# A change to a kernel

A Trainium2 kernel in raw Bass. Each change is traced through the code before it is run; then its result is given, and at the end why.

## The inputs

From the reference program:

~~~python
kernel_name = 'mk_seq_preln_d1_jaxref_r4_775e1c'
~~~

The reference program's inputs, by name, type and shape:

~~~text
L0_attn_x: float32 [16, 512, 256]
L0_attn_alpha: float32 []
L0_attn_Wq: float32 [256, 256]
L0_attn_bq: float32 [256]
L0_attn_Wk: float32 [256, 256]
L0_attn_bk: float32 [256]
L0_attn_Wv: float32 [256, 256]
L0_attn_bv: float32 [256]
L0_attn_W_o: float32 [16, 16, 16]
L0_attn_Wfc: float32 [256, 256]
L0_attn_bfc: float32 [256]
L0_ffn_W1: float32 [8, 256, 512]
L0_ffn_b1: float32 [8, 512]
L0_ffn_W3: float32 [8, 256, 512]
L0_ffn_b3: float32 [8, 512]
L0_ffn_W2: float32 [8, 512, 256]
L0_ffn_b2: float32 [8, 256]
L0_ffn_Wg: float32 [256, 8]
L0_ffn_bg: float32 [8]
L0_ffn_Wf: float32 [256, 256]
L0_ffn_bf: float32 [256]
~~~

## The kernel

This version passes the check below. Parts that the changes do not touch are left out, as marked.

~~~python
import numpy as np
import concourse.bass as bass
from concourse import mybir
from contextlib import ExitStack
F32 = mybir.dt.float32
F16 = mybir.dt.float16
BF16 = mybir.dt.bfloat16
I32 = mybir.dt.int32
U32 = mybir.dt.uint32
U16 = mybir.dt.uint16
ALU = mybir.AluOpType
ACT = mybir.ActivationFunctionType
AX = mybir.AxisListType
P = 128
B, S, D, H, HD = 16, 512, 256, 16, 16
MAX_W, MIN_W = 120, 24
HALF_MAX = MAX_W // 2
NT = S // P
NC = D // P
PAIRS = H // 2
Q = 64
NK = S // Q
ROUNDS = 2 * NK
WIN = Q + 2 * HALF_MAX
MAX_LEAD = 3
VALUE_LAG = 2
# ... lines 27 to 39 stand in the diff
BOUND = 1.01 * float(np.sqrt(D * P))
W_TINY = 2.0 ** -30
X_SCALE = 2.0 ** 10
# ... lines 43 to 48 left out
N_MATS, MAT = 3, NC * HID
assert MAT == KC * D
def window(k):
    lo, hi = max(0, Q * k - HALF_MAX), min(S, Q * k + Q + HALF_MAX)
    return lo, hi, lo - (Q * k - HALF_MAX)
def exists(b):
    return 0 <= b < B
def wait(eng, sem, value):
# ... lines 57 to 67 stand in the diff
             7: ("R", -2, 0), 9: ("QK", 3, 1), 10: ("G", -1, 0), 11: ("G", -1, 1), 12: ("QK", 3, 2), 13: ("M", 1, 0),
             14: ("G", -1, 2), 15: ("QK", 3, 3)}
def shared_bank_jobs():
# ... lines 71 to 84 left out
def filled(eng, s_full, stage, b, k):
    if exists(b):
        bank, _, value = job(stage, b, k)
        eng.wait_ge(s_full[bank], value)
def taken(eng, s_free, stage, b, k):
    if exists(b):
        bank, _, value = job(stage, b, k)
        eng.wait_ge(s_free[bank], value)
# ... lines 93 to 98 left out
def loaded_expert(i):
    return (i + 1) // 2 if i % 2 and 0 <= (i + 1) // 2 < NE else None
def split_expert(i):
# ... lines 102 to 111 stand in the diff
            return ctx.enter_context(nc.sbuf_tensor(name, shape, dt))
        def sem(name):
            return ctx.enter_context(nc.semaphore(name))
# ... lines 115 to 143 left out
        s_w2 = [sem(f"s_w2in{p}") for p in range(2)]
        s_w2f = [sem(f"s_w2fst{p}") for p in range(2)]
        s_b2c = sem("s_b2c")
        s_b2, s_b2a, s_b2p, s_id, s_wt, s_wtc, s_wf, s_wfc, s_wcc, s_bias = (
            sem(n) for n in ("s_b2", "s_b2a", "s_b2p", "s_id", "s_wt", "s_wtc", "s_wfp", "s_wfc", "s_wcc", "s_bias"))
        s_ld, s_wo, s_wz, s_mag, s_all, s_iota, s_exp, s_exped, s_wc, s_flu = (
            sem(n) for n in ("s_ld", "s_wo", "s_wz", "s_mag", "s_all", "s_iota", "s_exp", "s_exped", "s_wc", "s_flu"))
# ... lines 151 to 153 left out
        def _(sp):
# ... lines 155 to 164 left out
            for n, dst in (("bfc", keep["bfc_row"]), ("bf", keep["bf_row"])):
                sp.dma_start(dst[:], io[n].rearrange("(a n) -> a n", a=1).to_broadcast([P, D])).then_inc(s_ld, 16)
            sp.dma_start(keep["bg_row"][:], io["bg"].rearrange("(a n) -> a n", a=1).to_broadcast([P, 8])).then_inc(s_ld, 16)
            sp.dma_start(keep["wg"][:], io["Wg"].rearrange("(c p) n -> p c n", p=P)).then_inc(s_ld, 16)
            sp.dma_start(last2[:], io["x"][:, S - 2:S, :]).then_inc(s_ld, 16)
            sp.dma_start(alpha[:], io["alpha"].to_broadcast([P, 1])).then_inc(s_ld, 16)
            for k in range(2):
                sp.dma_start(first2[:, k:k + 1], io["x"][0:1, S - 2 + k, 0:1].to_broadcast([P, 1])).then_inc(s_ld, 16)
            for k, n in enumerate(("b1", "b3")):
                sp.dma_start(keep["b13"][:, k, :, :], io[n].rearrange("e (m p) -> p e m", p=P), allow_slow_non_contiguous=True).then_inc(s_ld, 16)
# ... lines 175 to 183 left out
        def _(pool):
            nc.gpsimd.iota(dist_i[:], pattern=[[1, WIN]], base=-HALF_MAX, channel_multiplier=-1).then_inc(s_iota, 1)
            for name in ("ident", "ident_bf", "ident_h"):
# ... lines 187 to 193 stand in the diff
            pool.drain()
            nc.gpsimd.affine_select(out=keep["before_bf"][:], in_=keep["ones_bf"][:], compare_op=ALU.is_gt, fill=0.0,
                                    base=0, pattern=[[1, P]], channel_multiplier=-1)
            nc.gpsimd.tensor_copy(keep["expert_row"][:], expert_i[:])
            nc.gpsimd.tensor_copy(keep["token"][:], token_i[:])
            nc.gpsimd.tensor_scalar(keep["region_row"][:], expert_i[:], float(REGION), -float(REGION), ALU.mult, ALU.add)
            for name in ("ident", "ident_bf", "ident_h"):
                last = nc.gpsimd.affine_select(out=keep[name][:], in_=keep[name][:], compare_op=ALU.not_equal, fill=1.0,
# ... lines 202 to 206 left out
            nc.gpsimd.partition_all_reduce(mag_all[:], mag[:], P, bass.bass_isa.ReduceOp.max).then_inc(s_all, 1)
            pool.wait_ge(s_flu, 1)
            nc.gpsimd.partition_all_reduce(fluct_all[:], fluct[:], P, bass.bass_isa.ReduceOp.add).then_inc(s_all, 1)
        @block.scalar
        def _(act):
            def load_w2(e):
                act.dma_start(w2[e % 2][:], io["W2"][e].rearrange("(c p) d -> p c d", p=P)).then_inc(s_w2[e % 2], 16)
            def sigmoid_exp(k):
                act.wait_ge(s_exp, k + 1)
                nc.scalar.activation(sg[:, 4 * k + 1:4 * k + 2], sg[:, 4 * k:4 * k + 1], ACT.Exp, scale=-1.0).then_inc(s_exped, 1)
            load_w2(0)
            load_w2(1)
            def copy_transposed(e):
                act.wait_ge(s_wt, e + 1)
                nc.scalar.activation(w2_t[e % 2][:], p_w2t[:, e % 2], ACT.Copy).then_inc(s_wtc, 1)
# ... lines 222 to 224 left out
            for e in range(NE):
# ... lines 226 to 230 left out
                nc.scalar.activation(w2f[e % 2][:], p_w2f[:, e % 2], ACT.Copy).then_inc(s_wfc, 1)
# ... lines 232 to 247 left out
            def transposes(e):
                pe.wait_ge(s_w2[e % 2], 16 * (e // 2 + 1))
                for c in range(NC):
                    for k in range(KC):
                        last = nc.tensor.transpose(p_w2t[:, e % 2, c, P * k:P * k + P], w2[e % 2][:, k, P * c:P * c + P], keep["ident"][:])
                last.then_inc(s_wt, 1)
# ... lines 254 to 280 left out
        def _(dve):
# ... lines 282 to 290 left out
            nc.vector.tensor_copy(b2_all[:], b2_t[:, :, :, None].to_broadcast([P, NC, NE, P])).then_inc(s_b2a, 1)
# ... lines 292 to 298 left out
            for k in range(2):
                last = nc.vector.tensor_reduce(out=mag[:, M_BQ + k:M_BQ + k + 1], in_=b_cols[:, NC * k:NC * k + NC],
                                               axis=AX.X, op=ALU.max, apply_absolute_value=True)
            for k in range(2):
                last = nc.vector.tensor_reduce(out=mag[:, M_EB + NE * k:M_EB + NE * k + NE], in_=keep["b13"][:, k], axis=AX.X, op=ALU.max,
                                               apply_absolute_value=True)
            last.then_inc(s_mag, 1)
            dve.wait_ge(s_b2p, 1)
            nc.vector.tensor_copy(keep["b2_rows"][:], p_w2f[:].rearrange("p a k d -> p (a k) d")).then_inc(s_b2c, 1)
# ... lines 308 to 379 left out
def build_attention(nc, io, keep):
    with ExitStack() as ctx:
        def sb(name, shape, dt=F32):
            return ctx.enter_context(nc.sbuf_tensor(name, shape, dt))
        def pb(name, shape, dt=F32):
            return ctx.enter_context(nc.psum_tensor(name, shape, dt))
        def sem(name):
            return ctx.enter_context(nc.semaphore(name))
        xt = [sb(f"x_in{p}", [P, NT, D]) for p in range(HELD)]
# ... lines 389 to 391 left out
        rows = [sb(f"rows{p}", [P, NT, ROW], F16) for p in range(3)]
# ... lines 393 to 413 left out
        gw = [sb(f"gw{j}", [P, NT]) for j in range(TOPK)]
# ... lines 415 to 419 left out
        ranks, first = sb("ranks", [P, 2, NT, NE]), [sb(f"first{j}", [P, NT]) for j in range(TOPK)]
        qs, ks, v, mx = keep["qs"], keep["ks"], keep["v"], keep["mx"]
        unscale = keep["unscale"]
        cnt_i, cnt_f = sb("cnt_i", [P, NE], I32), sb("cnt_f", [P, NE])
        first_f, fill_f = sb("first_f", [P, NE + 1]), sb("fill_f", [P, NE])
        mags, w_pow = sb("mags", [P, NE, N_MATS]), sb("w_pow", [P, NE, N_MATS])
        bound = sb("bound", [P, 2, NE])
        s_tab, s_mags, s_fill = sem("s_tab"), sem("s_mags"), sem("s_fill_first")
# ... lines 428 to 443 left out
        s_stack = [[sem(f"s_stack{gk}{p}") for p in range(2)] for gk in range(2)]
        s_mrow = sem("s_mrow")
        s_x2st, s_scat = sem("s_x2st"), [sem(f"s_scat{p}") for p in range(3)]
        s_lg, s_ge, s_ch, s_xo = sem("s_lg"), sem("s_ge"), sem("s_ch"), sem("s_xo")
        s_mv1, s_rs1, s_xn = sem("s_mv1"), sem("s_rs1"), sem("s_xn")
        s_mv2, s_rs2, s_x2n = sem("s_mv2"), sem("s_rs2"), sem("s_x2n")
        s_full = [sem(f"s_full{p}") for p in range(2)]
        s_free = [sem(f"s_free{p}") for p in range(2)]
        s_xh, s_qk = sem("s_xh"), sem("s_qk")
        s_sc, s_mx = sem("s_sc"), sem("s_mx")
        s_st, s_pr, s_pv = sem("s_st"), sem("s_pr"), sem("s_pv")
        s_placed = sem("s_placed")
        s_att, s_res, s_hi2, s_lo2 = sem("s_att"), sem("s_res"), sem("s_hi2"), sem("s_lo2")
        s_taken = sem("s_taken")
# ... lines 458 to 463 left out
        def _(sp):
# ... lines 465 to 467 left out
            def load_x(b):
                taken(sp, s_free, "D", b - HELD, 1)
                sp.dma_start(xt[b % HELD][:], io["x"][b].rearrange("(t p) d -> p t d", p=P)).then_inc(s_x[b % 2], 16)
# ... lines 471 to 542 left out
            sp.wait_ge(s_fill, 16)
        @block.gpsimd
        def _(pool):
# ... lines 546 to 554 left out
                taken(pool, s_free, "QK", b, k)
                nc.gpsimd.tensor_tensor(qk_lo[:, k, :], qf[:, k, :], qk_hi[:, k, :], ALU.subtract).then_inc(s_qk, 1)
# ... lines 557 to 569 stand in the diff
                    pool.drain()
                nc.gpsimd.tensor_tensor(pos[:], ranks[:, 0], runs[:, 0:NT, :], ALU.add)
                pool.drain()
                nc.gpsimd.tensor_copy(runs[:, 0, :], runs[:, NT, :])
                nc.gpsimd.tensor_tensor(pos[:], pos[:], keep["region_row"][:, None, :].to_broadcast([P, NT, NE]), ALU.add)
                nc.gpsimd.tensor_scalar(keep["token"][:], keep["token"][:], float(S), 0.0, ALU.add, ALU.add)
                pool.drain()
                for j in range(TOPK):
                    nc.gpsimd.tensor_tensor(pick2[:], one[j][:], pos[:], ALU.mult)
                    pool.drain()
                    for half in (4, 2):
                        nc.gpsimd.tensor_tensor(pick2[:, :, 0:half], pick2[:, :, 0:half], pick2[:, :, half:2 * half], ALU.add)
                        pool.drain()
                    nc.gpsimd.tensor_tensor(slot[:], pick2[:, :, 0], pick2[:, :, 1], ALU.add)
                    pool.drain()
                    last = nc.gpsimd.tensor_copy(slots[b % 3][:, j, :], slot[:])
# ... lines 586 to 591 stand in the diff
            def all_magnitudes(e):
                pool.wait_ge(s_wsum, e + 1)
# ... lines 594 to 597 left out
            def residual_bias(b):
                pool.wait_ge(s_xn, b + 1)
                nc.gpsimd.tensor_tensor(xt[b % HELD][:], xt[b % HELD][:], keep["bfc_row"][:, None, :].to_broadcast([P, NT, D]), ALU.add).then_inc(s_res, 1)
# ... lines 601 to 603 left out
            def low_rows(b):
                pool.wait_ge(s_hi2, b + 1)
                nc.gpsimd.tensor_tensor(rows[b % 3][:, :, D:2 * D], x2n[:], rows[b % 3][:, :, 0:D], ALU.subtract).then_inc(s_lo2, 1)
# ... lines 607 to 641 left out
            for p in range(3):
                pool.wait_ge(s_scat[p], 16 * TOPK * NT * len(range(p, B, 3)))
        @block.scalar
        def _(act):
# ... lines 646 to 651 left out
            def transposed_hi(b, c):
# ... lines 653 to 656 left out
                nc.scalar.activation(xh[b % 2][:, c, :], p_sh[:, bank, :], ACT.Copy).then_inc(s_xh, 1)
            def scaled_qk(b, k):
# ... lines 659 to 662 left out
                nc.scalar.activation(qf[:, k, :], p_sh[:, bank, :], ACT.Identity, bias=keep["qk_bias"][:, k:k + 1],
                                     scale=unscale[:, k // 2:k // 2 + 1])
                nc.scalar.activation(qk_hi[:, k, :], p_sh[:, bank, :], ACT.Identity, bias=keep["qk_bias"][:, k:k + 1],
                                     scale=unscale[:, k // 2:k // 2 + 1]).then_inc(s_free[bank], 1)
            def scaled_values(b, k):
# ... lines 668 to 671 left out
                nc.scalar.activation(v[b % 3][:, 4 * k:4 * k + 4, :, 0:HD].rearrange("p j u d -> p (j u) d"),
                                     p_sh[:, bank, :].rearrange("p (n d) -> p n d", d=HD), ACT.Copy, scale=unscale[:, 2:3]).then_inc(s_free[bank], 1)
            def exps(b, n):
                r = ROUNDS * b + n
                lo, hi, _ = window(n % NK)
                act.wait_ge(s_st, r + 1)
                wait(act, s_pv, r - 2)
                nc.scalar.activation(probs[r % 3][:, :, 0:hi - lo].rearrange("p (e s) w -> p e s w", e=2),
                                     p_exp[:, :, 0:2 * WIN].rearrange("p e (s w) -> p e s w", s=2)[:, :, :, 0:hi - lo],
                                     ACT.Exp, scale=unscale[:, 3:4]).then_inc(s_pr, 1)
            def maxima(b):
# ... lines 683 to 685 left out
                nc.scalar.activation(m_rows[:], p_sh[0:Q, bank, 0:P], ACT.Copy, scale=-1.0 / M_SCALE).then_inc(s_free[bank], 1)
            def gate_operand(b, c):
                bank, _, full = job("G", b, c)
                act.wait_ge(s_full[bank], full)
                nc.scalar.activation(xt2[:, c, :], p_sh[:, bank, :], ACT.Copy).then_inc(s_free[bank], 1)
            def high_rows(b):
                act.wait_ge(s_x2n, b + 1)
                wait(act, s_scat[b % 3], 128 * (b // 3))
                nc.scalar.activation(rows[b % 3][:, :, 0:D], x2n[:], ACT.Copy).then_inc(s_hi2, 1)
# ... lines 695 to 773 left out
        def _(dve):
# ... lines 775 to 789 left out
            def first_stats(b):
# ... lines 791 to 796 left out
                nc.vector.tensor_scalar(var1[:], mv1[:, :, 1], EPS, X_SCALE ** -2, ALU.add, ALU.mult).then_inc(s_mv1, 1)
# ... lines 798 to 805 left out
            def magnitudes(e):
                dve.wait_ge(s_magr, 16 * e + 16)
                nc.vector.tensor_reduce(out=w_sum[:], in_=w_rows[:].rearrange("p q k -> p k q"), axis=AX.X, op=ALU.max).then_inc(s_wsum, 1)
# ... lines 809 to 817 left out
            def row_max(r):
                b, gk, k = r // ROUNDS, r % ROUNDS // NK, r % NK
                lo, hi, _ = window(k)
                if r % ROUNDS == 0:
                    filled(dve, s_full, "M", b - 2, 0)
                dve.wait_ge(s_sc, r + 1)
                maxes = mx[:, b % 2, 0:Q].rearrange("p (e s k) -> p e s k", e=2, k=NK)[:, :, 2 * gk:2 * gk + 2, k]
                nc.vector.tensor_reduce(out=maxes, in_=p_max[:, :, 0:2 * WIN].rearrange("p e (s w) -> p e s w", s=2)[:, :, :, 0:hi - lo],
                                        axis=AX.X, op=ALU.max).then_inc(s_mx, 1)
# ... lines 827 to 841 left out
            def residual(b, k):
# ... lines 843 to 847 left out
                nc.vector.tensor_tensor(x2[:, 2 * k:2 * k + 2, :], p_sh[:, bank, :].rearrange("p (t d) -> p t d", t=2),
                                        xt[b % HELD][:, 2 * k:2 * k + 2, :], ALU.add).then_inc(s_free[bank], 1)
# ... lines 850 to 854 left out
            def residual_out(b):
                dve.drain()
                nc.vector.tensor_tensor(x2[:], x2[:], keep["bf_row"][:, None, :].to_broadcast([P, NT, D]), ALU.add).then_inc(s_xo, 1)
            def logits(b):
                bank, _, full = job("G", b, 2)
                dve.wait_ge(s_full[bank], full)
                nc.vector.scalar_tensor_tensor(lg[:], p_sh[:, bank, 0:NT * NE].rearrange("p (t e) -> p t e", t=NT), 1.0 / X_SCALE,
                                               keep["bg_row"][:, None, :].to_broadcast([P, NT, NE]), ALU.mult, ALU.add).then_inc(s_free[bank], 1)
# ... lines 863 to 873 left out
            def choose(b, j):
# ... lines 875 to 881 left out
                nc.vector.tensor_tensor(pick[:], one[j][:], keep["expert_row"][:, None, :].to_broadcast([P, NT, NE]), ALU.mult)
# ... lines 883 to 889 left out
                else:
                    nc.vector.tensor_tensor(chosen[:], one[0][:], one[1][:], ALU.add).then_inc(s_ch, 1)
            def expert_tables():
                dve.wait_ge(s_placed, B)
                table = keep["table"]
                counts = keep["runs"][:, 0, :]
                nc.vector.tensor_scalar(cnt_i[:], counts, float(FT - 1), None, ALU.add)
                nc.vector.memset(first_f[:], 0.0)
                nc.vector.scalar_tensor_tensor(fill_f[:], keep["expert_row"][:], float(REGION), counts, ALU.mult, ALU.add)
                dve.drain()
# ... lines 900 to 911 stand in the diff
                nc.vector.tensor_scalar(mags[:], mags[:], W_TINY, None, ALU.max)
                dve.drain()
                nc.vector.tensor_scalar(w_pow[:].bitcast(U32), mags[:].bitcast(U32), 0x7F800000, None, ALU.bitwise_and)
                for k in range(2):
                    nc.vector.scalar_tensor_tensor(bound[:, k, :], mags[:, :, k], BOUND, keep["b_mag"][:, k, :], ALU.mult, ALU.add)
                dve.drain()
                nc.vector.tensor_tensor(bound[:, 0, :], bound[:, 0, :], bound[:, 1, :], ALU.mult)
                for k in range(2):
                    nc.vector.tensor_scalar(keep["undo13"][:, k, :], w_pow[:, :, k], 1.0 / (W_TOP * X_SCALE), None, ALU.mult)
                dve.drain()
                nc.vector.tensor_scalar(bound[:, 0, :].bitcast(U32), bound[:, 0, :].bitcast(U32), 0x7F800000, None, ALU.bitwise_and)
                dve.drain()
                nc.vector.reciprocal(keep["h_scale"][:], bound[:, 0, :])
# ... lines 925 to 930 stand in the diff
                for c in range(NC):
                    transposed_lo(b, c)
# ... lines 933 to 986 left out
        def _(pe):
# ... lines 988 to 991 left out
            def transposes(stage, b, c, src, ready):
                bank = shared(stage, b, c)
                if c == 0:
                    pe.wait_ge(ready, b + 1)
                for t in range(NT):
                    last = nc.tensor.transpose(p_sh[:, bank, P * t:P * t + P], src[:, t, P * c:P * c + P], keep["ident"][:])
                last.then_inc(s_full[bank], 1)
# ... lines 999 to 1022 left out
            def masked_scores(scores, n, left, right, depth):
                gk, k = n // NK, n % NK
                lo, hi, off = window(k)
# ... lines 1026 to 1039 left out
            def score_for_max(r):
# ... lines 1041 to 1044 left out
                masked_scores(p_max, n, qs[b % 2], ks[b % 2], 3 * HD).then_inc(s_sc, 1)
# ... lines 1046 to 1050 left out
            def weigh_values(r):
                b, gk, k = r // ROUNDS, r % ROUNDS // NK, r % NK
                lo, hi, _ = window(k)
# ... lines 1054 to 1128 left out
                    if exists(i - 2) and n == 7:
                        rank(i - 2)
def build_kept(nc, ctx):
# ... lines 1132 to 1138 stand in the diff
        return ctx.enter_context(nc.sbuf_tensor(name, shape, dt))
    for n in ("q", "k", "v"):
        keep[f"w{n}_hi"] = sb(f"w{n}_hi", [P, NC, D], F16)
        keep[f"w{n}_lo"] = sb(f"w{n}_lo", [P, NC, D], F16)
# ... lines 1143 to 1157 left out
    keep["ks"] = [sb(f"ks{p}", [P, PAIRS, S], F16) for p in range(2)]
    keep["v"] = [sb(f"v{p}", [P, NK, H // 2, 2 * HD]) for p in range(3)]
    keep["mx"] = sb("mx", [P, 2, P])
def build_experts(nc, io, kept):
    with ExitStack() as ctx:
        def sb(name, shape, dt=F32):
            return ctx.enter_context(nc.sbuf_tensor(name, shape, dt))
        def pb(name, shape, dt=F32):
            return ctx.enter_context(nc.psum_tensor(name, shape, dt))
# ... lines 1167 to 1374 stand in the diff
    io["w2f"] = nc.dram_tensor("w2f_scratch", [NE, P, MAT], F32, kind="Internal").ap()
    io["w_split"] = nc.dram_tensor("w_split", [NE, 2, P, N_MATS * MAT], F16, kind="Internal").ap()
    io["w_mags"] = nc.dram_tensor("w_mags", [NE, P, N_MATS], F32, kind="Internal").ap()
    with ExitStack() as ctx:
        kept = build_kept(nc, ctx)
        build_routing_kept(nc, ctx, kept)
        with ExitStack() as inner:
            build_attention_kept(nc, inner, kept)
            build_setup(nc, io, kept)
# ... lines 1384 to 1395 left out
    arrays, io = {}, {}
# ... lines 1397 to 1409 left out
        io[name] = nc.dram_tensor(f"in_{name}", a.shape, _mybir.dt.from_np(a.dtype), kind="ExternalInput").ap()
# ... lines 1411 to 1414 left out
~~~

## The check

Each version is built for the chip and then run in the instruction-level simulator with its race detector on. The run must end, and the outputs must be finite and agree with the reference within bounds. A version can fail by a data race, a semaphore race, a deadlock, NaN or inf, wrong values, a read of memory that it has not written, or a refusal by the build. The simulator fills memory that was never written with NaN and refuses most reads of bytes that still belong to an earlier tile. The race detector takes semaphore waits and drains, with what follows from them, as order. Queue order serves between TensorE's matmuls and transposes, except in the row-tile case below; on another engine it does not order a compute instruction's write after an earlier compute instruction's read, whatever the distance. It also counts as data races, when nothing orders them, two engines on one PSUM bank and 32-partition quadrant, reads included; two matmuls from different row tiles of one tiling mode into one bank and quadrant; and two Pool instructions in which different Q7 cores both read or both write the same 16 partitions, the cores being counted from each operand's start partition. A wait on an engine's compute instruction covers its earlier compute instructions. Most reads of SBUF or PSUM bytes last written under another tensor's name are refused, padding included.

## Change 1, to the kernel above

~~~diff
--- before.py
+++ after.py
@@ -27,13 +27,16 @@
 HELD = 6
 EPS = 1e-5
 NE, HID, TOPK = 8, 512, 2
-FT = 512
+FT = 256
 NB = FT // P
+MIN_TILES = 2
+FILL = MIN_TILES * FT
 KC = HID // P
 TOKENS = B * S
-REGION = TOKENS + FT
+REGION = TOKENS + FILL
 META = 8
-M_TOKEN, M_GATES, M_FIRST = 0, 2, 6
+M_TOKEN, M_GATE, M_SECOND = 0, 2, 4
+USED = 4
 ROW = 2 * D + META
 NOWHERE = 1 << 20
 NEG = -1e30
@@ -57,11 +60,10 @@
     if value <= 0:
         return
     eng.wait_ge(sem, value)
-def wait_on_tick(nc, pool, tick, column, sem, value):
+def after(eng, sem, value):
     if isinstance(value, int) and value <= 0:
         return
-    pool.wait_ge(sem, value)
-    nc.gpsimd.tensor_tensor(tick[:, column:column + 1], tick[:, NB:NB + 1], tick[:, NB:NB + 1], ALU.add)
+    eng.wait_ge(sem, value)
 LEAD_BATCHES = 2
 FIRST_STEP, LAST_STEP = -1, B + 2
 JOB_SLOTS = {0: ("V", 1, 0), 1: ("V", 1, 1), 2: ("T", 3, 0), 3: ("T", 3, 1), 4: ("D", -1, 0), 5: ("D", -1, 1), 6: ("QK", 3, 0),
@@ -102,10 +104,10 @@
     return i // 2 if i % 2 == 0 and 0 <= i // 2 < NE else None
 def stored_expert(i):
     return (i - 1) // 2 if i % 2 and 0 <= (i - 1) // 2 < NE else None
-T_COUNT, T_FIRST, T_FILL = range(3)
+T_COUNT, T_FIRST, T_FILL, T_LAST = range(4)
 def fill(nc, sp, io, kept, e, s_fill):
     at = sp.value_load(kept["table"][0:1, T_FILL, e:e + 1], min_val=e * REGION, max_val=e * REGION + TOKENS)
-    sp.dma_start(io["routed"][bass.ds(at, FT), :].rearrange("(p b) r -> p b r", p=P), kept["fill_rows"][:]).then_inc(s_fill, 16)
+    sp.dma_start(io["routed"][bass.ds(at, FILL), :].rearrange("(p b) r -> p b r", p=P), kept["fill_rows"][:]).then_inc(s_fill, 16)
 def build_setup(nc, io, keep):
     with ExitStack() as ctx:
         def sb(name, shape, dt=F32):
@@ -187,7 +189,6 @@
                 nc.gpsimd.memset(keep[name][:], 0.0)
             nc.gpsimd.memset(keep["neg_half"][:], -0.5)
             nc.gpsimd.memset(keep["half"][:], 0.5)
-            nc.gpsimd.memset(keep["tick"][:], 0.0)
             nc.gpsimd.memset(keep["ones_bf"][:], 1.0)
             nc.gpsimd.iota(expert_i[:], pattern=[[1, NE]], base=1, channel_multiplier=0)
             nc.gpsimd.iota(token_i[:], pattern=[[P, NT]], base=0, channel_multiplier=1)
@@ -557,13 +558,11 @@
             def place(b):
                 runs = keep["runs"]
                 words = rows[b % 3][:, :, 2 * D:ROW]
-                gate_words = words[:, :, M_GATES:M_GATES + 4].bitcast(F32)
                 taken(pool, s_free, "R", b, 0)
                 nc.gpsimd.tensor_tensor(runs[:, 1, :], runs[:, 0, :], ranks[:, 1, 0, :], ALU.add)
                 nc.gpsimd.tensor_copy(words[:, :, M_TOKEN:M_TOKEN + 2].bitcast(I32)[:, :, 0], keep["token"][:])
-                nc.gpsimd.tensor_copy(gate_words[:, :, 0], gw[0][:])
-                nc.gpsimd.tensor_copy(gate_words[:, :, 1], gw[1][:])
-                nc.gpsimd.tensor_copy(words[:, :, M_FIRST:M_FIRST + 2].bitcast(F32)[:, :, 0], first[0][:])
+                nc.gpsimd.tensor_copy(words[:, :, M_GATE:M_GATE + 2].bitcast(F32)[:, :, 0], gw[0][:])
+                nc.gpsimd.tensor_copy(words[:, :, M_SECOND:M_SECOND + 2].bitcast(F32)[:, :, 0], gw[1][:])
                 pool.drain()
                 for t in range(1, NT):
                     nc.gpsimd.tensor_tensor(runs[:, t + 1, :], runs[:, t, :], ranks[:, 1, t, :], ALU.add)
@@ -586,6 +585,12 @@
                 last.then_inc(s_placed, 1)
                 pool.drain()
             def scatter(b, j):
+                if j:
+                    words = rows[b % 3][:, :, 2 * D:ROW]
+                    pool.wait_ge(s_scat[b % 3], 128 * (b // 3) + 64)
+                    nc.gpsimd.tensor_copy(words[:, :, M_GATE:M_GATE + 2].bitcast(F32)[:, :, 0],
+                                          words[:, :, M_SECOND:M_SECOND + 2].bitcast(F32)[:, :, 0])
+                    pool.drain()
                 for t in range(NT):
                     nc.gpsimd.indirect_dma_start(out=io["routed"], out_offset=bass.IndirectOffsetOnAxis(
                         ap=slots[b % 3][:, j, t:t + 1], axis=0), in_=rows[b % 3][:, t, :].bitcast(U16), in_offset=None).then_inc(s_scat[b % 3], 16)
@@ -900,12 +905,13 @@
                 nc.vector.tensor_scalar(cnt_i[:], cnt_i[:], FT.bit_length() - 1, None, ALU.logical_shift_right)
                 nc.vector.tensor_scalar(table[:, T_FILL, :], fill_f[:], -float(REGION), None, ALU.add)
                 dve.drain()
-                nc.vector.tensor_scalar(cnt_f[:], cnt_i[:], 1.0, None, ALU.max)
+                nc.vector.tensor_scalar(cnt_f[:], cnt_i[:], float(MIN_TILES), None, ALU.max)
                 dve.drain()
                 nc.vector.tensor_copy(table[:, T_COUNT, :], cnt_f[:])
                 for e in range(NE):
                     nc.vector.tensor_tensor(first_f[:, e + 1:e + 2], first_f[:, e:e + 1], cnt_f[:, e:e + 1], ALU.add)
                     dve.drain()
+                nc.vector.tensor_scalar(table[:, T_LAST, :], first_f[:, 1:NE + 1], -1.0, None, ALU.add)
                 nc.vector.tensor_copy(table[:, T_FIRST, :], first_f[:, 0:NE]).then_inc(s_tab, 1)
             def expert_scales():
                 dve.wait_ge(s_mags, 48)
@@ -925,6 +931,13 @@
                 nc.vector.scalar_tensor_tensor(keep["undo2"][:], w_pow[:, :, 2], 1.0 / (W_TOP * W_TOP), bound[:, 0, :], ALU.mult, ALU.mult)
                 dve.drain()
                 nc.vector.tensor_scalar(keep["h_scale"][:], keep["h_scale"][:], W_TOP, None, ALU.mult)
+                def over_parts(x):
+                    return x[:, :, None].to_broadcast([P, NE, KC])
+                nc.vector.tensor_tensor(keep["undo"][:], keep["undo13"][:, 0, :], keep["undo13"][:, 1, :], ALU.mult)
+                nc.vector.tensor_tensor(keep["b13"][:, 0], keep["b13"][:, 0], over_parts(keep["undo13"][:, 1, :]), ALU.mult)
+                nc.vector.reciprocal(keep["redo3"][:], keep["undo13"][:, 1, :])
+                dve.drain()
+                nc.vector.tensor_tensor(keep["b13"][:, 1], keep["b13"][:, 1], over_parts(keep["redo3"]), ALU.mult)
             for b in range(LEAD_BATCHES):
                 norm_part_stats(b, range(NT))
                 first_stats(b)
@@ -1132,7 +1145,7 @@
     def sb(name, shape, dt=F32):
         return ctx.enter_context(nc.sbuf_tensor(name, shape, dt))
     keep = {"ident": sb("ident", [P, P]), "ident_h": sb("ident_h", [P, P], F16), "bf_row": sb("bf_row", [P, D]),
-            "runs": sb("runs", [P, NT + 1, NE]), "expert_row": sb("expert_row", [P, NE]), "tick": sb("tick", [P, NB + 1])}
+            "runs": sb("runs", [P, NT + 1, NE]), "expert_row": sb("expert_row", [P, NE])}
     return keep
 def build_attention_kept(nc, ctx, keep):
     def sb(name, shape, dt=F32):
@@ -1167,208 +1180,229 @@
         def sem(name):
             return ctx.enter_context(nc.semaphore(name))
         w = [kept["w_first"]] + [[sb(f"w_{n}{e}", [P, N_MATS, MAT], F16) for n in ("hi", "lo")] for e in range(1, NE)]
-        tile_rows = sb("tile_rows", [P, NB, ROW], U16)
-        meta_next = sb("meta_next", [P, NB, META], U16)
-        meta = sb("meta", [P, NB, META], U16)
-        gate = sb("gate", [P, NB])
-        gate_2 = sb("gate_2", [P, NB])
-        xt = [sb(f"xt_{n}", [P, NC, FT], F16) for n in ("hi", "lo")]
-        t1 = [sb(f"t1_{p}", [P, FT]) for p in range(2)]
-        t3 = [sb(f"t3_{p}", [P, FT]) for p in range(2)]
-        hf = [sb(f"hf_{p}", [P, FT]) for p in range(2)]
+        tile_rows = sb("tile_rows", [P, NB, 2 * D], U16)
+        words = sb("words", [P, NB, USED], U16)
+        tokens, nought = sb("tokens", [P, NB], I32), sb("nought", [P, 1], I32)
+        xt = sb("xt_parts", [P, 2, NC, FT], F16)
+        t1 = [sb(f"t1_{m}", [P, FT]) for m in range(KC)]
+        t3 = [sb(f"t3_{q}", [P, 2, FT]) for q in range(2)]
+        hf = [sb(f"hf_{q}", [P, 2, FT]) for q in range(2)]
         h = [sb(f"h_{n}", [P, KC, FT], F16) for n in ("hi", "lo")]
         y = sb("y", [P, NB, D])
         yw = sb("yw", [P, NB, D])
-        p_h = pb("p_h", [P, 2, 2, FT])
-        p_y = pb("p_y", [P, 2, 2, D])
+        p_h = pb("p_h", [P, KC, 2, FT])
+        p_y = pb("p_y", [P, NB, D])
         p_t = pb("p_t", [P, 2, NC, FT], F16)
         s_w = [sem(f"s_w{e}") for e in range(NE)]
-        s_fill, s_rows, s_t, s_tc, s_meta = sem("s_fill"), sem("s_rows"), sem("s_t"), sem("s_tc"), sem("s_meta")
-        s_h, s_t1, s_t3, s_p, s_silu, s_hi, s_lo = (sem(n) for n in ("s_h13", "s_t1", "s_t3", "s_prod", "s_silu", "s_hhi", "s_hlo"))
-        s_y, s_yb, s_yw, s_sc = sem("s_y"), sem("s_yb"), sem("s_yw"), sem("s_ysc")
-        s_next = sem("s_next")
+        s_fill, s_rows, s_words, s_tc = sem("s_fill"), sem("s_rows"), sem("s_words"), sem("s_tc")
+        s_t = sem("s_t")
+        s_h, s_t1, s_p, s_hi, s_lo = (sem(n) for n in ("s_h13", "s_t1", "s_prod", "s_hhi", "s_hlo"))
+        s_r, s_y, s_yw, s_tok = sem("s_result"), sem("s_y"), sem("s_yw"), sem("s_tokens")
+        s_sc = [sem(f"s_ysc{b}") for b in range(NB)]
         block = ctx.enter_context(nc.Block())
         MAX_TILES = TOKENS // FT
+        XT_PARTS = 2
+        def load_count(eng, e):
+            return eng.value_load(kept["table"][0:1, T_COUNT, e:e + 1], min_val=MIN_TILES, max_val=MAX_TILES)
+        def load_first(eng, e):
+            return eng.value_load(kept["table"][0:1, T_FIRST, e:e + 1], min_val=MIN_TILES * e, max_val=MAX_TILES * e)
+        def load_last(eng, e):
+            return eng.value_load(kept["table"][0:1, T_LAST, e:e + 1], min_val=MIN_TILES * (e + 1) - 1, max_val=MAX_TILES * (e + 1) - 1)
         def tiles(eng, body):
             for e in range(NE):
-                count = eng.value_load(kept["table"][0:1, T_COUNT, e:e + 1], min_val=1, max_val=MAX_TILES)
-                first = eng.value_load(kept["table"][0:1, T_FIRST, e:e + 1], min_val=e, max_val=e * MAX_TILES)
-                with eng.Fori(0, count) as j:
-                    body(e, j, first + j)
+                body(e, load_last(eng, e - 1) if e else None, e - 1)
+                count, first = load_count(eng, e), load_first(eng, e)
+                with eng.Fori(0, count - 1) as j:
+                    body(e, first + j, e)
+            return load_last(eng, NE - 1)
         @block.sync
         def _(sp):
             def weights(e):
                 for part in range(2):
                     sp.dma_start(w[e][part][:], io["w_split"][e, part].rearrange("p (k c) -> p k c", k=N_MATS)).then_inc(s_w[e], 16)
-            def load(e, j, g):
-                sp.wait_ge(s_t, g)
-                sp.wait_ge(s_next, g)
-                sp.dma_start(tile_rows[:], io["routed"][bass.ds(e * REGION + j * FT, FT), :].rearrange("(b p) r -> p b r", p=P)).then_inc(s_rows, 16)
+            def load(at, g):
+                after(sp, s_t, g)
+                sp.dma_start(tile_rows[:], io["routed"][bass.ds(at, FT), 0:2 * D].rearrange("(b p) r -> p b r", p=P)).then_inc(s_rows, 16)
             for e in range(NE):
                 if e:
                     sp.wait_ge(s_fill, 16 * e)
-                count = sp.value_load(kept["table"][0:1, T_COUNT, e:e + 1], min_val=1, max_val=MAX_TILES)
-                first = sp.value_load(kept["table"][0:1, T_FIRST, e:e + 1], min_val=e, max_val=e * MAX_TILES)
-                load(e, 0, first)
+                load(e * REGION, load_first(sp, e) if e else 0)
                 if e + 1 < NE:
                     fill(nc, sp, io, kept, e + 1, s_fill)
                     weights(e + 1)
-                with sp.Fori(1, count) as j:
-                    load(e, j, first + j)
-            last = sp.value_load(kept["table"][0:1, T_FIRST, NE - 1:NE], min_val=NE - 1, max_val=NE * MAX_TILES)
-            count = sp.value_load(kept["table"][0:1, T_COUNT, NE - 1:NE], min_val=1, max_val=MAX_TILES)
-            load(0, 0, last + count)
+                count, first = load_count(sp, e), load_first(sp, e)
+                with sp.Fori(0, count - 1) as j:
+                    load(e * REGION + FT + j * FT, first + j + 1)
+            last_tile = load_last(sp, NE - 1)
+            load(0, last_tile + 1)
         @block.tensor
         def _(pe):
             def transposes(g):
                 pe.wait_ge(s_rows, 16 * g + 16)
-                pe.wait_ge(s_tc, 4 * g)
+                after(pe, s_tc, XT_PARTS * g)
                 for part in range(2):
                     for c in range(NC):
                         for b in range(NB):
                             last = nc.tensor.transpose(p_t[:, part, c, P * b:P * b + P], tile_rows[:, b, D * part + P * c:D * part + P * c + P].bitcast(F16),
                                                        kept["ident_h"][:])
                 last.then_inc(s_t, 1)
-            transposes(0)
-            def hidden(e, g, m):
+            def hidden(e, p, m):
                 if m == 0:
-                    pe.wait_ge(s_tc, 4 * g + 4)
-                pe.wait_ge(s_t3, 4 * g + max(m - 1, 0))
-                pe.wait_ge(s_t1, 4 * g + max(m - 1, 0))
+                    pe.wait_ge(s_tc, XT_PARTS if p is None else XT_PARTS * p + 2 * XT_PARTS)
+                if m % 2 == 0 and p is not None:
+                    pe.wait_ge(s_p, KC * p + m + 2)
                 for k in range(2):
                     for n, (a, x) in enumerate(((0, 0), (0, 1), (1, 0))):
                         for c in range(NC):
-                            last = nc.tensor.matmul(p_h[:, m % 2, k, :], w[e][a][:, k, HID * c + P * m:HID * c + P * m + P], xt[x][:, c, :],
+                            last = nc.tensor.matmul(p_h[:, m, k, :], w[e][a][:, k, HID * c + P * m:HID * c + P * m + P], xt[:, x, c, :],
                                                     start=(n == 0 and c == 0), stop=(n == 2 and c == NC - 1))
                 last.then_inc(s_h, 1)
             def result(e, g, m):
                 if m == 0:
-                    pe.wait_ge(s_yb, 2 * g)
-                pe.wait_ge(s_lo, 4 * g + (m + 1))
+                    after(pe, s_y, g)
+                if m % 2 == 0:
+                    pe.wait_ge(s_lo, 2 * g + m // 2 + 1)
                 for b in range(NB):
                     for n, (a, v) in enumerate(((0, 0), (0, 1), (1, 0))):
-                        last = nc.tensor.matmul(p_y[:, b // 2, b % 2, :], h[a][:, m, P * b:P * b + P], w[e][v][:, 2, D * m:D * m + D],
-                                                start=(m == 0 and n == 0 and b % 2 == 0), stop=(m == KC - 1 and n == 2),
+                        last = nc.tensor.matmul(p_y[:, b, :], h[a][:, m, P * b:P * b + P], w[e][v][:, 2, D * m:D * m + D],
+                                                start=(m == 0 and n == 0 and b == 0), stop=(m == KC - 1 and n == 2),
                                                 skip_group_check=True)
-                if m == KC - 1:
-                    last.then_inc(s_y, 1)
-            def body(e, j, g):
-                for m in range(KC):
-                    hidden(e, g, m)
-                for m in range(KC):
-                    if m == KC // 2:
-                        transposes(g + 1)
-                    result(e, g, m)
-            for e in range(NE):
-                if e:
+                if m % 2:
+                    last.then_inc(s_r, 1)
+            def body(e, p, before):
+                if e and before != e:
                     pe.wait_ge(s_w[e], 32)
-                count = pe.value_load(kept["table"][0:1, T_COUNT, e:e + 1], min_val=1, max_val=MAX_TILES)
-                first = pe.value_load(kept["table"][0:1, T_FIRST, e:e + 1], min_val=e, max_val=e * MAX_TILES)
-                with pe.Fori(0, count) as j:
-                    body(e, j, first + j)
+                hidden(e, p, 0)
+                hidden(e, p, 1)
+                if p is not None:
+                    result(before, p, 0)
+                transposes(1 if p is None else p + 2)
+                hidden(e, p, 2)
+                hidden(e, p, 3)
+                if p is not None:
+                    for m in range(1, KC):
+                        result(before, p, m)
+            transposes(0)
+            last_tile = tiles(pe, body)
+            for m in range(KC):
+                result(NE - 1, last_tile, m)
         @block.scalar
         def _(act):
-            def copy_parts(g):
+            def high_columns(g):
                 act.wait_ge(s_t, g + 1)
-                act.wait_ge(s_h, 4 * g)
-                for c in range(NC):
-                    nc.scalar.activation(xt[0][:, c, :], p_t[:, 0, c, :], ACT.Copy).then_inc(s_tc, 1)
-            copy_parts(0)
-            def body(e, j, g):
-                for m in range(KC + 1):
-                    if m < KC:
-                        act.wait_ge(s_h, 4 * g + (m + 1))
-                        act.wait_ge(s_p, 4 * g + max(m - 1, 0))
-                        nc.scalar.activation(t1[m % 2][:], p_h[:, m % 2, 0, :], ACT.Identity, bias=kept["b13"][:, 0, e, m:m + 1],
-                                             scale=kept["undo13"][:, 0, e:e + 1]).then_inc(s_t1, 1)
-                    if m >= 1:
-                        k = m - 1
-                        act.wait_ge(s_p, 4 * g + (k + 1))
-                        nc.scalar.activation(hf[k % 2][:], t3[k % 2][:], ACT.Silu).then_inc(s_silu, 1)
-                        act.drain()
-                        if k == 0:
-                            act.wait_ge(s_y, g)
-                        nc.scalar.activation(h[0][:, k, :], hf[k % 2][:], ACT.Copy, scale=kept["h_scale"][:, e:e + 1]).then_inc(s_hi, 1)
-                copy_parts(g + 1)
-                act.wait_ge(s_sc, 64 * g)
+                after(act, s_h, KC * g)
+                nc.scalar.activation(xt[:, 0], p_t[:, 0], ACT.Copy).then_inc(s_tc, 1)
+            high_columns(0)
+            def first_factor(e, g, m):
+                act.wait_ge(s_h, KC * g + m + 1)
+                nc.scalar.activation(t1[m][:], p_h[:, m, 0, :], ACT.Identity, bias=kept["b13"][:, 0, e, m:m + 1],
+                                     scale=kept["undo"][:, e:e + 1]).then_inc(s_t1, 1)
+            def silu(e, g, p, q):
+                act.wait_ge(s_p, KC * g + 2 * q + 2)
+                nc.scalar.activation(hf[q][:], t3[q][:], ACT.Silu)
+                act.drain()
+                if p is not None:
+                    act.wait_ge(s_r, 2 * p + q + 1)
+                nc.scalar.activation(h[0][:, 2 * q:2 * q + 2, :], hf[q][:], ACT.Copy, scale=kept["h_scale"][:, e:e + 1]).then_inc(s_hi, 1)
+            def load_words(at, g):
+                after(act, s_tok, NB * g)
+                act.dma_start(words[:], io["routed"][bass.ds(at, FT), 2 * D:2 * D + USED].rearrange("(b p) r -> p b r", p=P)).then_inc(s_words, 16)
+            def weighted(g):
+                act.wait_ge(s_words, 16 * g + 16)
+                act.wait_ge(s_y, g + 1)
                 for b in range(NB):
-                    if b % 2 == 0:
-                        act.wait_ge(s_yb, 2 * g + b // 2 + 1)
-                    nc.scalar.activation(yw[:, b, :], y[:, b, :], ACT.Copy, scale=gate[:, b:b + 1]).then_inc(s_yw, 1)
-            tiles(act, body)
+                    after(act, s_sc[b], 16 * g)
+                    nc.scalar.activation(yw[:, b, :], y[:, b, :], ACT.Copy,
+                                         scale=words[:, b, M_GATE:M_GATE + 2].bitcast(F32)).then_inc(s_yw, 1)
+            def body(e, p, at):
+                g = 0 if p is None else p + 1
+                first_factor(e, g, 0)
+                first_factor(e, g, 1)
+                if p is not None:
+                    load_words(at, p)
+                first_factor(e, g, 2)
+                high_columns(g + 1)
+                first_factor(e, g, 3)
+                silu(e, g, p, 0)
+                silu(e, g, p, 1)
+                if p is not None:
+                    weighted(p)
+            at = None
+            for e in range(NE):
+                body(e, load_last(act, e - 1) if e else None, at)
+                count, first = load_count(act, e), load_first(act, e)
+                with act.Fori(0, count - 1) as j:
+                    body(e, first + j, e * REGION + j * FT)
+                at = e * REGION + count * FT - FT
+            last_tile = load_last(act, NE - 1)
+            load_words(at, last_tile)
+            weighted(last_tile)
         @block.vector
         def _(dve):
-            def copy_parts(g):
+            def copy_columns(g):
                 dve.wait_ge(s_t, g + 1)
-                dve.wait_ge(s_h, 4 * g)
-                for c in range(NC):
-                    nc.vector.tensor_copy(xt[1][:, c, :], p_t[:, 1, c, :]).then_inc(s_tc, 1)
-            def next_words():
-                dve.drain()
-                nc.vector.tensor_copy(meta_next[:], tile_rows[:, :, 2 * D:ROW]).then_inc(s_next, 1)
-            def gate_weights(e, g):
-                dve.drain()
-                dve.wait_ge(s_yw, 4 * g)
-                dve.wait_ge(s_sc, 64 * g)
-                nc.vector.tensor_copy(meta[:], meta_next[:]).then_inc(s_meta, 1)
-                weights, first = meta_next[:, :, M_GATES:M_GATES + 4].bitcast(F32), meta_next[:, :, M_FIRST:M_FIRST + 2].bitcast(F32)[:, :, 0]
-                nc.vector.scalar_tensor_tensor(gate[:], first, float(e + 1), weights[:, :, 0], ALU.is_equal, ALU.mult)
-                nc.vector.scalar_tensor_tensor(gate_2[:], first, float(e + 1), weights[:, :, 1], ALU.not_equal, ALU.mult)
-                dve.drain()
-                nc.vector.tensor_tensor(gate[:], gate[:], gate_2[:], ALU.add)
-            copy_parts(0)
-            next_words()
-            def split(e, g, k):
-                dve.wait_ge(s_hi, 4 * g + (k + 1))
-                nc.vector.scalar_tensor_tensor(h[1][:, k, :], hf[k % 2][:], kept["h_scale"][:, e:e + 1], h[0][:, k, :],
+                after(dve, s_h, KC * g)
+                nc.vector.tensor_copy(xt[:, 1], p_t[:, 1]).then_inc(s_tc, 1)
+            def product(e, g, m):
+                dve.wait_ge(s_t1, KC * g + m + 1)
+                nc.vector.scalar_tensor_tensor(t3[m // 2][:, m % 2, :], p_h[:, m, 1, :], kept["b13"][:, 1, e, m:m + 1], t1[m][:],
+                                               ALU.add, ALU.mult).then_inc(s_p, 1)
+            def split(e, g, q):
+                dve.wait_ge(s_hi, 2 * g + q + 1)
+                nc.vector.scalar_tensor_tensor(h[1][:, 2 * q:2 * q + 2, :], hf[q][:], kept["h_scale"][:, e:e + 1], h[0][:, 2 * q:2 * q + 2, :],
                                                ALU.mult, ALU.subtract).then_inc(s_lo, 1)
-            def body(e, j, g):
-                for m in range(KC):
-                    dve.wait_ge(s_h, 4 * g + (m + 1))
-                    dve.wait_ge(s_silu, 4 * g + max(m - 1, 0))
-                    nc.vector.tensor_scalar(t3[m % 2][:], p_h[:, m % 2, 1, :], kept["undo13"][:, 1, e:e + 1], kept["b13"][:, 1, e, m:m + 1],
-                                            ALU.mult, ALU.add).then_inc(s_t3, 1)
-                    dve.drain()
-                    dve.wait_ge(s_t1, 4 * g + (m + 1))
-                    nc.vector.tensor_tensor(t3[m % 2][:], t3[m % 2][:], t1[m % 2][:], ALU.mult).then_inc(s_p, 1)
-                    if m >= 1:
-                        split(e, g, m - 1)
-                split(e, g, KC - 1)
-                copy_parts(g + 1)
-                gate_weights(e, g)
-                next_words()
-                dve.wait_ge(s_y, g + 1)
-                dve.wait_ge(s_yw, 4 * g)
-                for k in range(2):
-                    nc.vector.scalar_tensor_tensor(y[:, 2 * k:2 * k + 2, :], p_y[:, k], kept["undo2"][:, e:e + 1],
-                                                   kept["b2_rows"][:, e, None, :].to_broadcast([P, 2, D]), ALU.mult, ALU.add).then_inc(s_yb, 1)
-            tiles(dve, body)
+            def take_result(e, g):
+                dve.wait_ge(s_r, 2 * g + 2)
+                after(dve, s_yw, NB * g)
+                nc.vector.scalar_tensor_tensor(y[:], p_y[:], kept["undo2"][:, e:e + 1],
+                                               kept["b2_rows"][:, e, None, :].to_broadcast([P, NB, D]), ALU.mult, ALU.add).then_inc(s_y, 1)
+            def body(e, p, before):
+                g = 0 if p is None else p + 1
+                for m in range(KC - 1):
+                    product(e, g, m)
+                copy_columns(g + 1)
+                product(e, g, KC - 1)
+                split(e, g, 0)
+                if p is not None:
+                    take_result(before, p)
+                split(e, g, 1)
+            copy_columns(0)
+            take_result(NE - 1, tiles(dve, body))
         @block.gpsimd
         def _(pool):
-            def body(e, j, g):
-                pool.drain()
-                pool.wait_ge(s_meta, g + 1)
+            def body(g):
                 for b in range(NB):
-                    wait_on_tick(nc, pool, kept["tick"], b, s_yw, 4 * g + (b + 1))
+                    if b == 0:
+                        after(pool, s_sc[NB - 1], 16 * g)
+                    pool.wait_ge(s_yw, NB * g + (b + 1))
+                    nc.gpsimd.tensor_tensor(tokens[:, b:b + 1], words[:, b, M_TOKEN:M_TOKEN + 2].bitcast(I32),
+                                            nought[:], ALU.add).then_inc(s_tok, 1)
+                    pool.drain()
                     nc.gpsimd.indirect_dma_start(out=io["out"].rearrange("b s d -> (b s) d"), out_offset=bass.IndirectOffsetOnAxis(
-                        ap=meta[:, b, M_TOKEN:M_TOKEN + 2].bitcast(I32), axis=0), in_=yw[:, b, :], in_offset=None,
-                        bounds_check=TOKENS - 1, oob_is_err=False, compute_op=ALU.add).then_inc(s_sc, 16)
-            tiles(pool, body)
-            last = pool.value_load(kept["table"][0:1, T_FIRST, NE - 1:NE], min_val=NE - 1, max_val=NE * MAX_TILES)
-            count = pool.value_load(kept["table"][0:1, T_COUNT, NE - 1:NE], min_val=1, max_val=MAX_TILES)
-            pool.wait_ge(s_sc, 64 * (last + count))
+                        ap=tokens[:, b:b + 1], axis=0), in_=yw[:, b, :], in_offset=None,
+                        bounds_check=TOKENS - 1, oob_is_err=False, compute_op=ALU.add).then_inc(s_sc[b], 16)
+            nc.gpsimd.memset(nought[:], 0)
+            pool.drain()
+            last_tile = load_last(pool, NE - 1)
+            body(0)
+            with pool.Fori(1, last_tile + 1) as g:
+                body(g)
+            for b in range(NB):
+                pool.wait_ge(s_sc[b], 16 * last_tile + 16)
 def build_routing_kept(nc, ctx, keep):
     def sb(name, shape, dt=F32):
         return ctx.enter_context(nc.sbuf_tensor(name, shape, dt))
     keep["b_mag"] = sb("b_mag", [P, 2, NE])
     keep["w_first"] = [sb(f"w_first_{n}", [P, N_MATS, MAT], F16) for n in ("hi", "lo")]
-    keep["fill_rows"] = sb("fill_rows", [P, NB, ROW], U16)
+    keep["fill_rows"] = sb("fill_rows", [P, FILL // P, ROW], U16)
+    keep["undo"] = sb("undo", [P, NE])
+    keep["redo3"] = sb("redo3", [P, NE])
     keep["b13"] = sb("b13", [P, 2, NE, KC])
     keep["b2_rows"] = sb("b2_rows", [P, NE, D])
     keep["h_scale"] = sb("h_scale", [P, NE])
     keep["undo13"] = sb("undo13", [P, 2, NE])
     keep["undo2"] = sb("undo2", [P, NE])
-    keep["table"] = sb("table", [P, 3, NE], I32)
+    keep["table"] = sb("table", [P, 4, NE], I32)
 def build_program(nc, io):
     io = dict(io)
     io["routed"] = nc.dram_tensor("routed", [NE * REGION, ROW], U16, kind="Internal").ap()
~~~

### Trace

1. The hunks in order.
 - Constants: FT 512 to 256 (NB 4 to 2), MIN_TILES=2, FILL=512, REGION=TOKENS+512; metadata words become token, gate, second.
 - `wait_on_tick` becomes `after`; `tick` is removed.
 - `T_LAST` is added; `fill` uses FILL.
 - `place` writes the gates into `words`; `scatter(b, 1)` swaps the gate after a wait on `s_scat`.
 - `expert_tables` takes the max with 2 and writes row T_LAST.
 - `expert_scales` adds `undo`, `redo3` and in-place scaling of `b13`.
 - `build_experts`: new tensors `words`, `tokens`, `nought`, `xt`, `t1`, `t3`, `hf`; PSUM `p_h`, `p_y`, `p_t` reshaped; semaphores `s_words`, `s_r`, `s_tok`, `s_sc[b]`; all five queues rewritten.
 - Kept tensors: `fill_rows` FILL//P, `undo`, `redo3`, `table` with 4 rows.

2. Constants. FILL is 512, so REGION keeps its old value of TOKENS+512. A fill of 512 rows after a count c covers up to c+512. Tiles cover max(2, ceil(c/256))*256, which is at most max(512, c+255). The padding is enough, and `fill_rows` has 4 blocks as before.

3. `scatter`, j=1. Could the gate be overwritten under the j=0 DMAs? Each use of slot b%3 adds 2*4*16=128, and j=0 adds 64. The wait is `128 * (b // 3) + 64`: 64 for b=0, 192 for b=3. That is exactly all of j=0, and the `pool.drain()` orders the copy before the j=1 descriptors.

4. `expert_tables`. `first_f[:, 1:NE+1]` is complete after the loop's last drain. T_LAST is written before the T_FIRST write that raises `s_tab`, and a wait covers earlier instructions. For e=0 with count 2 the last is 1, the minimum that `load_last` allows.

5. `expert_scales`. `undo13` is written, then several drains pass before the new reads. `redo3` is written and drained before the last multiply reads it; the two `b13` halves are disjoint. With t1=(W1 sum)*u1*u3+b1*u3 and (p+b3/u3)*t1, the product equals the old one.

6. Semaphores of the tile pipeline. PE `hidden` for g=0 waits `s_tc` 2; for p=0 (g=1) it waits 4, and `s_p` 2 at m=0 and 4 at m=2. Tile 0 gives `s_p` 1 to 4, so the banks of m=0,1 are free at 2. For p=5: `s_tc` 14 and `s_p` 22, 24. `result(e, p, 0)` waits `s_y` p and `s_lo` 2p+1, both from work that precedes it. ACT `silu` waits `s_r` 2p+q+1, raised at m=1 and m=3, before rewriting `h[0]`. No cycle appears: PE reaches `result(p, 1)` after `hidden(g, 3)`, which needs products of tile p, not of tile g.

7. Reuse of SBUF. `t3` is rewritten by `product(g+1)` after `s_t1` 4(g+1)+1, which ACT raises after tile g's `silu`. `t1` is rewritten after `s_h` of a hidden that waited on `s_p`. `hf[q]` is rewritten after `s_r`, whose matmuls waited on `s_lo`. `words` is reloaded after `s_tok` NB*p; the Pool reads of both blocks followed `s_yw`, so ACT's own reads of `words` are covered too. `tokens[:, b]` is rewritten for g after `s_yw`, which ACT raised after `s_sc[b]` 16g. All are closed.

8. PSUM `p_h` is [P, 4, 2, 256] fp32: per m, 2*256*4=2048 bytes, one bank each. ACT reads half 0 in `first_factor`, DVE reads half 1 in `product`. Do they meet in a bank? `dve.wait_ge(s_t1, KC * g + m + 1)` puts DVE after ACT's read of bank m, and PE rewrites bank m only after `s_p`. Closed. The k=1 start clears the bank's bits after the k=0 group has finished, so no sum is lost.

9. `p_y` is 2*256*4=2048 bytes, one bank. Only `b == 0` at m=0 starts; the Trainium skill's PSUM page says a first_mm clears the whole bank in the written quadrants, so block 1 finds clear bits and overwrites. DVE reads it after `s_r` 2g+2, and PE returns after `s_y`. Closed.

10. `p_t` is [P, 2, NC, FT] F16. Previously one part held 2*512*2=2048 bytes, a bank of its own. Now it holds 2*256*2=1024 bytes, so the whole tensor is 2048 bytes and both parts lie in one bank. Who reads it? ACT: `nc.scalar.activation(xt[:, 0], p_t[:, 0], ACT.Copy)`; DVE: `nc.vector.tensor_copy(xt[:, 1], p_t[:, 1])`. Is there an order between them? On the first trip `high_columns(0)` waits `s_t` 1, with `after` skipped for the value 0. `copy_columns(0)` waits `s_t` 1 likewise. Neither waits on `s_tc` or on anything the other raises. They are the first instructions of their queues in this block, both released by the same `last.then_inc(s_t, 1)`.

11. Could a later trip order them? On tile g, ACT runs `first_factor` 2, then `high_columns(g+1)`, then `first_factor` 3. DVE runs `product` 2 (needs `s_t1` 4g+3, from `first_factor` 2), then `copy_columns(g+1)`, and only afterwards `product` 3 (needs 4g+4, which would cover `high_columns`). DVE's copy is therefore after ACT's `first_factor` 2 but not after `high_columns`. In the other direction ACT waits on `s_t` and `s_h` 4(g+1); nothing from DVE's copy. So the pair is unordered on every trip, in the same bank and all four quadrants.

12. Does reading disjoint columns matter? The Trainium skill's PSUM page states that ScalarE and VectorE reads in one bank and quadrant collide even at disjoint columns, reads against reads included. The check counts the same pair as a data race.

13. Weighing. Semaphore counts, SBUF reuse, filling and arithmetic close. The unordered ACT and DVE reads of the single `p_t` bank exist from the first tile on every schedule, caused by the halved FT while both copies kept their shared `s_t` trigger. The forecast is a data race on that bank.

Verdict before the run: it fails with a data race (chance of passing: 5 in 100).

### Result

The version read memory that it had not written, or went out of bounds.

~~~text
RuntimeError: Attempt to read data for sbuf tensor rows0 (id: 92) accessed memory that's potentially conflicting with
  - w2f1 (line 114, 
~~~

## Trying a fix

The message, cut after "(line 114, ", says that a read of `rows0` meets bytes that may still belong to `w2f1`, a setup tensor. `ROW` is 2*256+8 = 520 words. `place` now writes words 512-513 (token), 514-515 (gate) and 516-517 (second gate). The change removed the `M_FIRST` copy into 518-519 and left `META = 8`, yet `scatter` sends `rows[b % 3][:, t, :]` whole. The printed writers reach none of those two words, in any of the three `rows` tensors. A repair must write them or drop them. `META = 6` drops them everywhere, as nothing printed reads them. Separately, steps 10 to 12 hold: both parts of `p_t` share a 2048-byte bank, read by ACT and DVE without order. Doubling its column dimension gives each part a bank.

~~~diff
--- before.py
+++ after.py
@@ -35,5 +35,5 @@
 TOKENS = B * S
 REGION = TOKENS + FILL
-META = 8
+META = 6
 M_TOKEN, M_GATE, M_SECOND = 0, 2, 4
 USED = 4
@@ -1193,5 +1193,5 @@
         p_h = pb("p_h", [P, KC, 2, FT])
         p_y = pb("p_y", [P, NB, D])
-        p_t = pb("p_t", [P, 2, NC, FT], F16)
+        p_t = pb("p_t", [P, 2, 2 * NC, FT], F16)
         s_w = [sem(f"s_w{e}") for e in range(NE)]
         s_fill, s_rows, s_words, s_tc = sem("s_fill"), sem("s_rows"), sem("s_words"), sem("s_tc")
@@ -1292,5 +1292,5 @@
                 act.wait_ge(s_t, g + 1)
                 after(act, s_h, KC * g)
-                nc.scalar.activation(xt[:, 0], p_t[:, 0], ACT.Copy).then_inc(s_tc, 1)
+                nc.scalar.activation(xt[:, 0], p_t[:, 0, 0:NC], ACT.Copy).then_inc(s_tc, 1)
             high_columns(0)
             def first_factor(e, g, m):
@@ -1343,5 +1343,5 @@
                 dve.wait_ge(s_t, g + 1)
                 after(dve, s_h, KC * g)
-                nc.vector.tensor_copy(xt[:, 1], p_t[:, 1]).then_inc(s_tc, 1)
+                nc.vector.tensor_copy(xt[:, 1], p_t[:, 1, 0:NC]).then_inc(s_tc, 1)
             def product(e, g, m):
                 dve.wait_ge(s_t1, KC * g + m + 1)
~~~

Every word of a 518-word row is now written before its scatter, and 518 is even, so the 4-byte views stay aligned. `p_h`, `p_y` and `p_t` take 4+1+2 = 7 of 8 banks; the copies read only the columns that the transposes write. No semaphore count moves. The risk is a left-out line that relies on 8 metadata words, or a further fault in the new pipeline that the early stop hid. A pass is likely. Chance of passing: 84 in 100.

The patched version passed the check.

The pass confirms that a row without its last two words removes the refused read. That is a cure, and it adds no wait. The `p_t` hunk separates the two readers by bank, but no run tested it alone. "as nothing printed reads them" is false: `in_=rows[b % 3][:, t, :].bitcast(U16)` read both words, and only their values went unused. The patched version was not run on a chip.

## Why change 1 failed

The deciding rule is the check's: most reads of SBUF or PSUM bytes last written under another tensor's name are refused, padding included. The message names no instruction, but the scatter is the only printed reader of words 518-519, and the version whose rows end before them passed. Before the change the `M_FIRST` copy of `first[0]` protected these words.

On a chip the stale words would only travel into `routed`. The expert loads take `0:2 * D` and `2 * D:2 * D + USED`, so nothing printed consumes them; only the checker objects.

The trace in hindsight. Step 3 is true but stopped short. It closed on "That is exactly all of j=0", counting `s_scat` but never asking whether every column the scatter reads is written. Step 1 even noted that the metadata words became three, without adding 3*2 = 6 against `META = 8`.

Step 7 is false in saying that `hf[q]` is rewritten after `s_r`: the `ACT.Silu` write precedes that wait. It is safe because the `s_p` increment it waits on comes from a product that follows the previous tile's `split` on DVE.

The `p_t` bank race of steps 10 to 12 is sound by the code and the PSUM page, but no run showed it: the failing run stopped at the read of `rows0`, and the patched version does not have it. Step 13 is false in saying that SBUF reuse closes, and so it erred in forecasting the race as the failure.

To carry over. When a change drops a field from a row that is still copied whole, add up the words written against the row width, because a scatter of the full row reads the leftover columns too.
